# Tensor engine wait that guards a shared PSUM bank in the unrolled tail of the row pipeline

A Trainium2 kernel in raw Bass, reviewed for correctness before it was run.

## The reference

~~~python
import numpy as np
import jax
import jax.numpy as jnp
def _softmax(x, axis=-1):
    return jax.nn.softmax(x, axis=axis)
def _gelu(x):
    return jax.nn.gelu(x, approximate=True)
def _silu(x):
    return jax.nn.silu(x)
def _sigmoid(x):
    return jax.nn.sigmoid(x)
def _layernorm(x, axis=-1, eps=1e-5):
    m = jnp.mean(x, axis=axis, keepdims=True)
    v = jnp.var(x, axis=axis, keepdims=True)
    return (x - m) / jnp.sqrt(v + eps)
def _scatter_add(tgt, idx, src, axis=0):
    return tgt.at[idx].add(src)
def _segment_sum(src, seg, n):
    return jax.ops.segment_sum(src, seg, n)
kernel_name = 'mk_metaformer_d1_conv_nhwc128_115a66'
def setup_inputs(seed: int = 0):
    np.random.seed(seed)
    _w = jnp.asarray
    def _rec_inputs():
        import jax
        import jax.numpy as jnp
        _gk = jax.random.key(seed)
        x = 7.22e-05 + 1 * jax.random.normal(jax.random.fold_in(_gk, 1), (1, 256, 256, 128), jnp.float32)
        return x
    x = _rec_inputs()
    def _L0_conv_setup():
        import jax, jax.numpy as jnp
        import numpy as np
        D = 128
        C = 64
        H = 4
        L = 256
        N = 1
        EPS = 1e-05
        def _layernorm(x, gamma, beta):
            mu = jnp.mean(x, axis=-1, keepdims=True)
            var = jnp.mean(jnp.square(x - mu), axis=-1, keepdims=True)
            return (x - mu) * jax.lax.rsqrt(var + EPS) * gamma + beta
        key = jax.random.key(seed)
        ks = jax.random.split(key, 10)
        pair_rep = jax.random.normal(ks[0], (N, L, L, D), dtype=jnp.float32)
        mask = (jax.random.uniform(ks[1], (N, L, L)) < 0.9).astype(jnp.float32)
        s = 1.0 / np.sqrt(D)
        Wq = jax.random.normal(ks[2], (D, H * C), dtype=jnp.float32) * s
        Wk = jax.random.normal(ks[3], (D, H * C), dtype=jnp.float32) * s
        Wv = jax.random.normal(ks[4], (D, H * C), dtype=jnp.float32) * s
        Wb = jax.random.normal(ks[5], (D, H), dtype=jnp.float32) * s
        Wu = jax.random.normal(ks[6], (D, H * C), dtype=jnp.float32) * s
        bu = jnp.zeros((H * C,), dtype=jnp.float32)
        Wo = jax.random.normal(ks[7], (H * C, D), dtype=jnp.float32) / np.sqrt(H * C)
        bo = jnp.zeros((D,), dtype=jnp.float32)
        gamma = jnp.ones((D,), dtype=jnp.float32)
        beta = jnp.zeros((D,), dtype=jnp.float32)
        return dict(pair_rep=pair_rep, mask=mask, gamma=gamma, beta=beta, Wq=Wq, Wk=Wk, Wv=Wv, Wb=Wb, Wu=Wu, bu=bu, Wo=Wo, bo=bo)
    _L0_conv_all = _L0_conv_setup()
    _L0_conv_in = {k: v for k, v in _L0_conv_all.items() if k in ('mask', 'gamma', 'beta', 'Wq', 'Wk', 'Wv', 'Wb', 'Wu', 'bu', 'Wo', 'bo', )}
    del _L0_conv_all
    def _L0_ffn_setup():
        import jax, jax.numpy as jnp
        import numpy as np
        B, N, D, C, E, K = (8, 8192, 128, 128, 8, 2)
        key = jax.random.key(seed)
        k0, k1, k2 = jax.random.split(key, 3)
        x = jax.random.normal(k0, (B, N, D), dtype=jnp.float32)
        router_w = jax.random.normal(k1, (D, E), dtype=jnp.float32) * 0.05
        router_b = jnp.zeros((E,), dtype=jnp.float32)
        expert_w = jax.random.normal(k2, (E, D, C), dtype=jnp.float32) * (1.0 / np.sqrt(D))
        expert_b = jnp.zeros((E, C), dtype=jnp.float32)
        return {'x': x, 'router_w': router_w, 'router_b': router_b, 'expert_w': expert_w, 'expert_b': expert_b}
    _L0_ffn_all = _L0_ffn_setup()
    _L0_ffn_in = {k: v for k, v in _L0_ffn_all.items() if k in ('router_w', 'router_b', 'expert_w', 'expert_b', )}
    del _L0_ffn_all
    return {
        "x": x,
        "L0_conv_mask": _L0_conv_in["mask"],
        "L0_conv_gamma": _L0_conv_in["gamma"],
        "L0_conv_beta": _L0_conv_in["beta"],
        "L0_conv_Wq": _L0_conv_in["Wq"],
        "L0_conv_Wk": _L0_conv_in["Wk"],
        "L0_conv_Wv": _L0_conv_in["Wv"],
        "L0_conv_Wb": _L0_conv_in["Wb"],
        "L0_conv_Wu": _L0_conv_in["Wu"],
        "L0_conv_bu": _L0_conv_in["bu"],
        "L0_conv_Wo": _L0_conv_in["Wo"],
        "L0_conv_bo": _L0_conv_in["bo"],
        "L0_ffn_router_w": _L0_ffn_in["router_w"],
        "L0_ffn_router_b": _L0_ffn_in["router_b"],
        "L0_ffn_expert_w": _L0_ffn_in["expert_w"],
        "L0_ffn_expert_b": _L0_ffn_in["expert_b"],
    }
def reference(x, L0_conv_mask, L0_conv_gamma, L0_conv_beta, L0_conv_Wq, L0_conv_Wk, L0_conv_Wv, L0_conv_Wb, L0_conv_Wu, L0_conv_bu, L0_conv_Wo, L0_conv_bo, L0_ffn_router_w, L0_ffn_router_b, L0_ffn_expert_w, L0_ffn_expert_b):
    import jax
    import jax.numpy as jnp
    def _L0_conv_ref(pair_rep, mask, gamma, beta, Wq, Wk, Wv, Wb, Wu, bu, Wo, bo):
        import jax, jax.numpy as jnp
        import numpy as np
        D = 128
        C = 64
        H = 4
        L = 256
        N = 1
        EPS = 1e-05
        def _layernorm(x, gamma, beta):
            mu = jnp.mean(x, axis=-1, keepdims=True)
            var = jnp.mean(jnp.square(x - mu), axis=-1, keepdims=True)
            return (x - mu) * jax.lax.rsqrt(var + EPS) * gamma + beta
        x = _layernorm(pair_rep, gamma, beta)
        n, s, _, _ = x.shape
        q = x @ Wq * C ** (-0.5)
        q = q.reshape(n, s, s, H, C)
        k = (x @ Wk).reshape(n, s, s, H, C)
        v = (x @ Wv).reshape(n, s, s, H, C)
        dpa = jnp.einsum('nsqhc,nsvhc->nsqvh', k, q)
        pair_bias = x @ Wb
        bias = 1000000000.0 * (mask - 1.0)
        dpa = dpa + bias[:, None, :, :, None]
        attention = jax.nn.softmax(dpa + pair_bias[:, None], axis=3)
        out = jnp.einsum('nsqvh,nsvhc->nsqhc', attention, v)
        fu = jax.nn.sigmoid(x @ Wu + bu).reshape(n, s, s, H, C)
        out = out * fu
        out = out.reshape(n, s, s, H * C) @ Wo + bo
        out = out * mask[..., None]
        return out
    def _L0_ffn_ref(x, router_w, router_b, expert_w, expert_b):
        import jax, jax.numpy as jnp
        import numpy as np
        B, N, D, C, E, K = (8, 8192, 128, 128, 8, 2)
        router_probs = jax.nn.softmax(x @ router_w + router_b, axis=-1)
        top_p, top_i = jax.lax.top_k(router_probs, K)
        top_p = top_p / jnp.sum(top_p, axis=-1, keepdims=True)
        expert_out = jnp.einsum('bnd,edc->bnec', x, expert_w) + expert_b
        gathered = jnp.take_along_axis(expert_out, top_i[..., None], axis=2)
        return jnp.einsum('bnk,bnkc->bnc', top_p, gathered)
    def _gn(v, G=32, eps=1e-5):
        B_, H_, W_, C_ = v.shape
        g = v.reshape(B_, H_, W_, G, C_ // G)
        m = jnp.mean(g, axis=(1, 2, 4), keepdims=True)
        s = jnp.var(g, axis=(1, 2, 4), keepdims=True)
        return ((g - m) / jnp.sqrt(s + eps)).reshape(v.shape)
    def _ln_c(v, eps=1e-6):
        m = jnp.mean(v, axis=-1, keepdims=True)
        s = jnp.var(v, axis=-1, keepdims=True)
        return (v - m) / jnp.sqrt(s + eps)
    def _ln_t(v, eps=1e-5):
        m = jnp.mean(v, axis=-1, keepdims=True)
        s = jnp.var(v, axis=-1, keepdims=True)
        return (v - m) / jnp.sqrt(s + eps)
    def _to_tokens(v):
        B_, H_, W_, C_ = v.shape
        return v.reshape(B_, H_ * W_, C_)
    def _from_tokens(t, like):
        return t.reshape(like.shape)
    x = x + _L0_conv_ref(_ln_c(x), L0_conv_mask, L0_conv_gamma, L0_conv_beta, L0_conv_Wq, L0_conv_Wk, L0_conv_Wv, L0_conv_Wb, L0_conv_Wu, L0_conv_bu, L0_conv_Wo, L0_conv_bo)
    t = _to_tokens(x)
    t = t + _L0_ffn_ref(_ln_t(t), L0_ffn_router_w, L0_ffn_router_b, L0_ffn_expert_w, L0_ffn_expert_b)
    x = _from_tokens(t, x)
    return x
_drawn_inputs = setup_inputs
def setup_inputs(seed=0):
    import zlib
    import numpy as np
    out = dict(_drawn_inputs(seed))
    spreads = {'L0_conv_gamma': (1.0, 0.2),
     'L0_conv_beta': (0.0, 0.1),
     'L0_conv_bu': (0.0, 0.1),
     'L0_conv_bo': (0.0, 0.1),
     'L0_ffn_router_b': (0.0, 0.1),
     'L0_ffn_expert_b': (0.0, 0.1)}
    factors = {}
    for name, (base, spread) in spreads.items():
        noise = np.random.default_rng([zlib.crc32(name.encode()), seed]).standard_normal(out[name].shape)
        drawn = base * np.exp(spread * noise) if base else spread * noise
        out[name] = jnp.asarray(drawn.astype(out[name].dtype))
    for name, factor in factors.items():
        out[name] = (out[name] * factor).astype(out[name].dtype)
    return out
~~~

## The kernel before

This version deadlocked:

~~~text
DeadlockException: Deadlock detected!
simulate(): machine quiescent with 8 timeline(s) still parked — deadlock:
  core 0 I-1183: parked on SemWait { wait: SyncWait { sync_type: semaphore, id: 169, ant_name: Some("v_s_s"), wait_mode: sem_ge_imm, wait_value: Some(257), wait_reg: None }, receive_overhead_ns: 12 }
  core 0 I-1636: parked on SemWait { wait: SyncWait { sync_type: semaphore, id: 144, ant_name: Some("tt_ready"), wait_mode: sem_ge_imm, wait_value: Some(256), wait_reg: None }, receive_overhead_ns: 4 }
  core 0 I-179: parked on SemWait { wait: SyncWait { sync_type: semaphore, id: 222, ant_name: Some("out_s"), wait_mode: sem_ge_imm, wait_value: Some(256), wait_reg: None }, receive_overhead_ns: 0 }
  core 0 I-2696: parked on SemWait { wait: SyncWait { sync_type: semaphore, id: 165, ant_name: Some("tthi_s"), wait_mode: sem_ge_imm, wait_value: Some(256), wait_reg: None }, receive_overhead_ns: 7 }
  core 0 I-2698: parked on DeviceAcquire { device: Engine { engine: DVE, component: WAIT_STAGE }, role: OTHER, parts: DeviceParts { mask: 65535, mode: 0 } }
  core 0 I-2700: parked on DeviceAcquire { device: Engine { engine: DVE, component: WAIT_STAGE }, role: OTHER, parts: DeviceParts { mask: 65535, mode: 0 } }
  core 0 I-2702: parked on DeviceAcquire { device: Engine { engine: DVE, component: WAIT_STAGE }, role: OTHER, parts: DeviceParts { mask: 65535, mode: 0 } }
[cut]
~~~

Parts that the change does not touch are left out, as marked.

~~~python
from contextlib import ExitStack
import concourse.bass as bass
from concourse import mybir
ALU = mybir.AluOpType
ACT = mybir.ActivationFunctionType
F32 = mybir.dt.float32
F32R = mybir.dt.float32r
U32 = mybir.dt.uint32
def metaformer_kernel(nc, x, mask, gamma, beta, Wq, Wk, Wv, Wb, Wu, bu, Wo, bo,
                      router_w, router_b, expert_w, expert_b, eye, iota8, out):
    _, ROWS, L, D = x.shape
    HC = Wq.shape[1]
    H = Wb.shape[1]
    C = HC // H
    E = router_w.shape[1]
    P = 128
    T = L // P
    BLK = HC // P
    PAIRS = ROWS // 2
    SCALE = float(C) ** -0.5
    EPS_X, EPS_LN, EPS_T = 1e-6, 1e-5, 1e-5
    EXC = 3
# ... lines 23 to 26 left out
    with ExitStack() as ctx:
        def sb(name, shape, dt=F32):
            return ctx.enter_context(nc.sbuf_tensor(name, shape, dt))
        def sem(name):
            return ctx.enter_context(nc.semaphore(name))
        def sems(name, n):
            return [sem(f"{name}{k}") for k in range(n)]
        S = [ctx.enter_context(nc.psum_tensor(f"scores{h}", [P, 512], F32)) for h in range(H)]
        G = [ctx.enter_context(nc.psum_tensor(f"general{k}", [P, 512], F32)) for k in range(3)]
        O = ctx.enter_context(nc.psum_tensor("attended", [P, 512], F32))
        EC_BANK = (S[1], G[1])
# ... lines 38 to 53 left out
        EW = E * D + E
# ... lines 55 to 104 left out
        Y = sb("Y", [P, T, E * D])
# ... lines 106 to 157 left out
        thu_s = sem("thu_s")
        v_s_s = sem("v_s_s")
        lgt_s = sems("lgt_s", 2 * H)
        x1_s = sem("x1_s")
# ... lines 162 to 205 left out
        def one(ap, r):
            return ap[r] if isinstance(r, int) else ap[bass.ds(r, 1)].squeeze(0)
        def drive1(eng, step):
            for m in range(4):
# ... lines 210 to 221 left out
                step(j, 0, None)
                step(j, 1, None)
            for i in range(ROWS - 2, ROWS + 2):
                step(i // 2, i % 2, i)
        def stages2(i):
            return [i is None or 0 <= i + 1 - k < ROWS for k in range(4)]
        block = ctx.enter_context(nc.Block())
        @block.sync
        def _(sp):
            for k, w in enumerate((Wq, Wk, Wv, Wu)):
                sp.dma_start(stage_w[:, 0, k * HC:(k + 1) * HC], w).then_inc(w_in, 16)
            sp.dma_start(stage_w[:, 1, :].rearrange("p (e c) -> p e c", e=E),
                         expert_w.rearrange("e d c -> d e c")).then_inc(w_in, 16)
            for dst, src in ((ident[:], eye), (iota[:], iota8),
                             (gam[:], gamma.rearrange("(d a) -> d a", a=1)),
                             (bet[:], beta.rearrange("(d a) -> d a", a=1)),
                             (bo_rows[:], bo.partition_broadcast(P)),
                             (rb_rows[:], router_b.partition_broadcast(P)),
                             (eb[:], expert_b), (wb[:], Wb),
                             (wo[:], Wo.rearrange("(b p) d -> p b d", p=P))):
                sp.dma_start(dst, src).then_inc(small_in, 16)
            with nc.allow_non_contiguous_dma(reason="256 biases"):
                sp.dma_start(bu_half[:], bu.rearrange("(b p) -> p b", p=P)).then_inc(small_in, 16)
            sp.dma_start(mask_q[:], mask.rearrange("a (p t) v -> p (a t) v", t=T)).then_inc(mask_in, 16)
            def step1(j, off, m):
                if not stages1(m)[0]:
                    return
                till(sp, xn1_pool, 4 * j + off - 3)
                till(sp, xn1_act, 4 * j + off - 3)
                sp.dma_start(x1p[:, off], one(x_pair, 4 * j + off)).then_inc(pair_in[off], 16)
                if m == 3:
                    sp.wait_ge(staged, 1)
                    sp.dma_start(stage_w[:, 0, 0:E], router_w).then_inc(w_in, 16)
            drive1(sp, step1)
            for r in range(2):
                sp.dma_start(xin[:, r], x_row[r]).then_inc(x_in[r], 16)
            def step2(j, off, i):
                _, b, _, d = stages2(i)
                if b and (i is None or i + 2 < ROWS):
                    till(sp, xb_s, at(j, off) + 1)
                    sp.dma_start(xin[:, off], one(x_row, at(j, off) + 2)).then_inc(x_in[off], 16)
                if d:
                    till(sp, out_s, at(j, off) - 1)
                    sp.dma_start(one(out_row, at(j, off) - 2), outb[:, off]).then_inc(stored[off], 16)
            drive2(sp, step2)
            for k in range(2):
                sp.wait_ge(stored[k], 16 * ROWS // 2)
        @block.tensor
        def _(pe):
            def transpose(dst, src):
                return nc.tensor.transpose(dst, src, ident[:])
            pe.wait_ge(small_in, 16 * 10)
            def step1(j, off, m):
                _, _, s2, s3 = stages1(m)
                par = off % 2
                if s2:
                    n = 4 * j + off - 1
                    till(pe, xn1_pool, n)
                    till(pe, xn1_act, n)
                    till(pe, xt1_s, n - 2)
                    for r in range(2):
                        for t in range(T):
                            mm = transpose(G[par][:, (r * T + t) * P:(r * T + t + 1) * P], xn1[:, par, r, t])
                    mm.then_inc(xt1_ready, 1)
                if s3:
                    n = 4 * j + off - 2
                    till(pe, xt1_s, n)
                    till(pe, bt_s, n - 2)
                    for k in range(2 * T):
                        mm = nc.tensor.matmul(S[1 - par][:, k * H:(k + 1) * H], xt1[:, 1 - par, k * P:(k + 1) * P],
                                              wb[:], start=True, stop=True)
                    mm.then_inc(pb_ready, 1)
            drive1(pe, step1)
            pe.wait_ge(bt_s, PAIRS)
            for h in range(H):
                for a in range(T):
                    for t in range(T):
                        mm = transpose(S[h][:, (a * T + t) * P:(a * T + t + 1) * P], biasT[:, t, h, a::T])
                mm.then_inc(bt_ready, 1)
            pe.wait_ge(mask_in, 16)
            for a in range(2):
                for b in range(T):
                    mm = transpose(O[:, (a * T + b) * P:(a * T + b + 1) * P], mask_q[:, a, b::T])
            mm.then_inc(mt_ready, 1)
            pe.wait_ge(tables, 1)
            def split_product(dst, left, right, lo_left=None, lo_right=None):
                nc.tensor.matmul(dst, left[0], right[0], start=True, stop=False)
                if lo_left:
                    pe.wait_ge(*lo_left)
                nc.tensor.matmul(dst, left[1], right[0], start=False, stop=False)
                if lo_right:
                    pe.wait_ge(*lo_right)
                return nc.tensor.matmul(dst, left[0], right[1], start=False, stop=True)
            def step2(j, off, i):
                A, B, Cc, Dd = stages2(i)
                row = at(j, off)
                na, nb, nc_ = row + 2, row + 1, row
                def scores(pair):
                    if pair == 0:
                        till(pe, qhi_s, nb)
                        till(pe, khi_s, nb)
                        till(pe, qlo_s, nb)
                        till(pe, klo_s, nb)
                    if pair == 0:
                        till(pe, ya_s[0], nb - 2)
                        till(pe, yc_s[0], nb - 2)
                        till(pe, thu_s, nb)
                        till(pe, pT_s[1], nb - 1)
                    else:
                        till(pe, ya_s[1], nb - 2)
                        till(pe, yb_s[1], nb - 2)
                        till(pe, pT_s[3], nb - 1)
                    for a in range(T):
                        for kp, qp in ((0, 0), (1, 0), (0, 1)):
                            for e in range(2):
                                rows = slice(e * C, (e + 1) * C)
                                mm = nc.tensor.matmul(
                                    S[2 * pair + e][:, a * L:(a + 1) * L],
                                    k2[kp][rows, pair * L + a * P:pair * L + (a + 1) * P],
                                    q2[qp][rows, pair * L:(pair + 1) * L],
                                    start=(kp, qp) == (0, 0), stop=(kp, qp) == (0, 1))
                    mm.then_inc(sc_ready[pair], 1)
                def probs_transposed(h):
                    till(pe, prob_s[h], nb)
                    for a in range(T):
                        for t in range(T):
                            mm = transpose(S[h][:, t * L + a * P:t * L + (a + 1) * P],
                                           prob[:, h, a, t * P:(t + 1) * P])
                    mm.then_inc(pt_ready[h], 1)
                def attend(pair):
                    till(pe, pT_s[2 * pair], nb)
                    till(pe, pT_s[2 * pair + 1], nb)
                    for t in range(T):
                        for e in range(2):
                            h = 2 * pair + e
                            mm = nc.tensor.matmul(O[e * C:(e + 1) * C, pair * L:(pair + 1) * L],
                                                  v_s[:, t, h * C:(h + 1) * C], pT[:, h, t * L:(t + 1) * L],
                                                  start=t == 0, stop=t == T - 1)
                    if pair == 1:
                        mm.then_inc(pv_ready, 1)
                def project_rows(bank, w, ready, blocks=range(BLK), lo=None):
                    for b in blocks:
                        cols = slice(b * P, (b + 1) * P)
                        mm = split_product(bank[:, b * L:(b + 1) * L], [w[0][:, cols], w[1][:, cols]],
                                           [xt[0][:], xt[1][:]], lo_right=lo if b == 0 else None)
                    if b == BLK - 1:
                        mm.then_inc(ready, 1)
                def experts(bank, t, first, width, ready):
                    cols = slice(first * D, first * D + width)
                    toks = slice(t * P, (t + 1) * P)
                    split_product(bank[:, 0:width], [tt[0][:, toks], tt[1][:, toks]],
                                  [we[0][:, cols], we[1][:, cols]]).then_inc(ready, 1)
                if B:
                    scores(0)
                if A:
                    till(pe, xn_s, na)
                    till(pe, x1w_s, nc_ - 1)
                    till(pe, v_s_s, nb)
                    for t in range(T):
                        mm = transpose(G[2][:, t * P:(t + 1) * P], xn[:, 1 - off, t])
                    mm.then_inc(xt_ready, 1)
                if Cc:
                    till(pe, gated_s, nc_)
                    till(pe, yb_s[0], nc_ - 1)
                    if B:
                        till(pe, klo_s, nb)
                    for a in range(T):
                        for b in range(BLK):
                            mm = nc.tensor.matmul(G[0][:, a * D:(a + 1) * D],
                                                  gated[:, b * L + a * P:b * L + (a + 1) * P], wo[:, b, :],
                                                  start=b == 0, stop=b == BLK - 1)
                    mm.then_inc(wo_ready, 1)
                if B:
                    scores(1)
                if A:
                    till(pe, yc_s[1], nc_ - 1)
                    till(pe, qlo_s, nb)
                    till(pe, xthi_s, na)
                    project_rows(G[1], wq, q_ready, lo=(xtlo_s, na))
                if B:
                    probs_transposed(0)
                    probs_transposed(1)
                if A:
                    if B:
                        till(pe, pT_s[0], nb)
                    project_rows(S[0], wu, u_ready)
                    if Cc:
                        till(pe, x1_s, nc_)
                    else:
                        till(pe, klo_s, nb)
                    project_rows(G[0], wk, k_ready, blocks=range(1))
                if B:
                    till(pe, gated_s, nb - 1)
                    till(pe, v_s_s, nb)
                    attend(0)
                if Cc:
                    till(pe, tn_s, nc_)
                    if A:
                        till(pe, xtf_s, na)
                    else:
                        till(pe, v_s_s, nb)
                        till(pe, x1w_s, nc_ - 1)
                    for t in range(T):
                        mm = transpose(G[2][:, t * P:(t + 1) * P], tn[:, t])
                    mm.then_inc(tt_ready, 1)
                if B:
                    probs_transposed(2)
                    probs_transposed(3)
                if A:
                    project_rows(G[0], wk, k_ready, blocks=range(1, BLK))
                if Cc:
                    till(pe, tthi_s, nc_)
                    till(pe, ttlo_s, nc_)
                    if B:
                        till(pe, pT_s[1], nb)
                    experts(S[1], 0, 2 * EXC, 2 * D + E, ec_ready[0])
                    if A:
                        till(pe, qlo_s, na)
                    experts(G[1], 1, 2 * EXC, 2 * D + E, ec_ready[1])
                if B:
                    attend(1)
                if A:
                    if Cc:
                        till(pe, ttlo_s, nc_)
                    else:
                        till(pe, xtf_s, na)
                    for t in range(T):
                        toks = slice(t * P, (t + 1) * P)
                        mm = split_product(G[2][:, t * HC:(t + 1) * HC], [xt[0][:, toks], xt[1][:, toks]],
                                           [wv[0][:], wv[1][:]])
                    mm.then_inc(v_ready, 1)
                if Cc:
                    if A:
                        till(pe, thu_s, na)
                    elif B:
                        till(pe, pT_s[0], nb)
                    experts(S[0], 0, 0, EXC * D, ea_ready[0])
                    if A:
                        till(pe, klo_s, na)
                    else:
                        till(pe, x1_s, nc_)
                    experts(G[0], 0, EXC, EXC * D, eb_ready[0])
                    till(pe, wt_s, nc_)
                    if A:
                        till(pe, v_s_s, na)
                    else:
                        till(pe, ttlo_s, nc_)
                    for t in range(T):
                        mm = transpose(G[2][0:E, t * P:(t + 1) * P], wt[:, t])
                    mm.then_inc(wT_ready, 1)
                    if B:
                        till(pe, pT_s[2], nb)
                    experts(S[2], 1, 0, EXC * D, ea_ready[1])
                    if B:
                        till(pe, pT_s[3], nb)
                    experts(S[3], 1, EXC, EXC * D, eb_ready[1])
                    till(pe, wT_s, nc_)
                    for a in range(T):
                        mm = nc.tensor.matmul(G[2][:, a * D:(a + 1) * D], wT[:, a * P:(a + 1) * P], eb[:],
                                              start=True, stop=True)
                    mm.then_inc(wb_ready, 1)
            drive2(pe, step2)
        @block.scalar
        def _(act):
            def step1(j, off, m):
                _, s1, s2, _ = stages1(m)
                par = off % 2
                if s1:
                    n = 4 * j + off
                    till(act, nb1_s, n)
                    till(act, xt1_ready, n - 2)
                    for t in range(T):
                        last = nc.scalar.activation(xn1[:, 1 - par, 1, t], x1p[:, (off + 3) % 4, 1, t], ACT.Identity,
                                                    bias=ln1[:, 1 - par, 1, 1, t:t + 1],
                                                    scale=ln1[:, 1 - par, 1, 0, t:t + 1])
                    last.then_inc(xn1_act, 1)
                if s2:
                    n = 4 * j + off - 1
                    till(act, xt1_ready, n)
                    till(act, pb_ready, n - 2)
                    nc.scalar.activation(xt1[:, par], G[par][:], ACT.Identity, bias=bet[:], scale=gam[:])\
                        .then_inc(xt1_s, 1)
            act.wait_ge(small_in, 16 * 10)
            drive1(act, step1)
            act.wait_ge(tables, 1)
            def step2(j, off, i):
                A, B, Cc, Dd = stages2(i)
                row = at(j, off)
                na, nb, nc_ = row + 2, row + 1, row
                def exps(h, a):
                    till(act, lgt_s[2 * h + a], nb)
                    till(act, rsum_s[h], nb - 1)
                    ex = nc.scalar.activation(prob[:, h, a], prob[:, h, a], ACT.Exp, scale=-1.0,
                                              bias=neg_max[:, h, a:a + 1], accum_out=sums[:, h, a:a + 1])
                    if a == T - 1:
                        ex.then_inc(exp_s[h], 1)
                def probs_out(h):
                    till(act, pt_ready[h], nb)
                    till(act, pv_ready, nb - 1)
                    nc.scalar.copy(pT[:, h], S[h][:]).then_inc(pT_s[h], 1)
                if A:
                    till(act, xt_ready, na)
                    till(act, xtlo_s, na - 1)
                    nc.scalar.activation(xt_f[:], G[2][:, 0:L], ACT.Identity, bias=bet[:], scale=gam[:])\
                        .then_inc(xtf_s, 1)
                if B:
                    exps(0, 0)
                    exps(0, 1)
                    exps(1, 0)
                    exps(1, 1)
                    exps(2, 0)
                    probs_out(0)
                    probs_out(1)
                    exps(2, 1)
                    exps(3, 0)
                if A:
                    till(act, q_ready, na)
                    till(act, sc_ready[1], nb)
                    nc.scalar.copy(q2[0][:], G[1][:]).then_inc(qhi_s, 1)
                if B:
                    exps(3, 1)
                if A:
                    till(act, u_ready, na)
                    till(act, gated_s, nc_)
                    for b in range(BLK):
                        last = nc.scalar.activation(th_u[:, 1 - off, b * L:(b + 1) * L], S[0][:, b * L:(b + 1) * L],
                                                    ACT.Tanh, bias=bu_half[:, b:b + 1], scale=0.5)
                    last.then_inc(thu_s, 1)
                if Cc:
                    till(act, tt_ready, nc_)
                    till(act, eb_ready[1], nc_ - 1)
                    nc.scalar.copy(tt[0][:], G[2][:, 0:L]).then_inc(tthi_s, 1)
                if B:
                    probs_out(2)
                    probs_out(3)
                if A:
                    till(act, k_ready, na)
                    nc.scalar.copy(k2[0][:], G[0][:]).then_inc(khi_s, 1)
                if Cc:
                    till(act, gap_s, nc_)
                    nc.scalar.activation(th_g[:], gap[:], ACT.Tanh, scale=0.5).then_inc(thg_s, 1)
                if A:
                    till(act, v_ready, na)
                    till(act, pv_ready, nb)
                    nc.scalar.copy(v_s[:].rearrange("p t c -> p (t c)"), G[2][:]).then_inc(v_s_s, 1)
                if Cc:
                    till(act, wT_ready, nc_)
                    till(act, wb_ready, nc_ - 1)
                    nc.scalar.copy(wT[:], G[2][0:E, 0:L]).then_inc(wT_s, 1)
            drive2(act, step2)
        @block.vector
        def _(dve):
            V = nc.vector
            V.memset(neg_half[:], -0.5).then_inc(consts, 1)
            dve.wait_ge(small_in, 16 * 10)
            V.tensor_scalar(bu_half[:], bu_half[:], 0.5, None, ALU.mult).then_inc(scaled, 1)
            V.tensor_scalar(wo[:], wo[:], 0.5, None, ALU.mult).then_inc(scaled, 1)
            dve.wait_ge(w_in, 16 * 5)
            V.tensor_scalar(stage_w[:, 0, 0:HC], stage_w[:, 0, 0:HC], -SCALE, None, ALU.mult).then_inc(scaled, 1)
            dve.wait_ge(scaled, 3)
            for k, w in enumerate((wq, wk, wv, wu)):
                V.tensor_copy(w[0][:], stage_w[:, 0, k * HC:(k + 1) * HC]).then_inc(hi_made, 1)
            V.tensor_copy(we[0][:, 0:E * D], stage_w[:, 1, :]).then_inc(hi_made, 1)
            dve.wait_ge(hi_made, 5)
            for k, w in enumerate((wq, wk, wv, wu)):
                lo = V.tensor_tensor(w[1][:], stage_w[:, 0, k * HC:(k + 1) * HC], w[0][:].bitcast(F32), ALU.subtract)
            lo.then_inc(staged, 1)
            V.tensor_tensor(we[1][:, 0:E * D], stage_w[:, 1, :], we[0][:, 0:E * D].bitcast(F32),
                            ALU.subtract).then_inc(staged, 1)
            def step1(j, off, m):
                s0, s1, _, s3 = stages1(m)
                par = off % 2
                n = 4 * j + off + 1
                if s0:
                    till(dve, pair_in[off], (j + 1) * 16)
                    till(dve, mv1_s, n - 2)
                    for k in range(4):
                        last = V.bn_stats(bn1[:, par, k], x1p[:, off, k // 2, k % 2])
                    last.then_inc(bn1_s, 1)
                if s1:
                    till(dve, rs1_s, n - 1)
                    V.scalar_tensor_tensor(ln1[:, 1 - par, :, 1, :],
                                           mv1[:, 1 - par, :, 0].rearrange("p (r t) -> p r t", r=2),
                                           -1.0, ln1[:, 1 - par, :, 0, :], ALU.mult, ALU.mult).then_inc(nb1_s, 1)
                if s0:
                    till(dve, nb1_s, n - 2)
                    till_alone(dve, bn1_s, n)
                    for k in range(4):
                        last = V.bn_aggr(mv1[:, par, k], bn1[:, par, k])
                    last.then_inc(mv1_s, 1)
                if s1:
                    till(dve, nb1_s, n - 1)
                    V.tensor_copy(ln_table[:, bass.ds(2 * (n - 2), 2), :],
                                  ln1[:, 1 - par].rearrange("p r k t -> p r (k t)")).then_inc(tab_s, 1)
                if s3:
                    till(dve, pb_ready, n - 3)
                    V.tensor_copy(biasT[:, :, :, bass.ds(2 * (n - 4), 2)],
                                  S[1 - par][:, 0:2 * T * H].rearrange("p (r t h) -> p t h r", r=2, t=T))\
                        .then_inc(bt_s, 1)
                if s0:
                    till(dve, mv1_s, n)
# ... lines 623 to 793 left out
        def _(pool):
            Q = nc.gpsimd
# ... lines 796 to 818 left out
            def normalise(j, off, par, n):
                row = n - 1
                till(pool, x_in[par], 16 * (j + (off + 2) // 2) + 16)
                till_alone(pool, xn_s, n - 1)
                src = ln_table[:, row, :] if isinstance(row, int) else ln_table[:, bass.ds(row, 1), :].squeeze(1)
                Q.tensor_copy(ln_row[:], src).then_inc(lnrow_s, 1)
                till(pool, lnrow_s, n)
# ... lines 826 to 830 left out
            def step2(j, off, i):
# ... lines 832 to 861 left out
                if B:
                    till_alone(pool, bom_s, nb - 1)
                    mrow = maskT[:].rearrange("p s a t -> p (s a) t")
                    src = mrow[:, row, :] if isinstance(row, int) else mrow[:, bass.ds(row, 1), :].squeeze(1)
                    Q.tensor_copy(m_row[:], src).then_inc(mrow_s, 1)
                    till(pool, mrow_s, nb)
# ... lines 868 to 877 left out
_INS = ['x', 'L0_conv_mask', 'L0_conv_gamma', 'L0_conv_beta', 'L0_conv_Wq', 'L0_conv_Wk', 'L0_conv_Wv', 'L0_conv_Wb',
        'L0_conv_Wu', 'L0_conv_bu', 'L0_conv_Wo', 'L0_conv_bo', 'L0_ffn_router_w', 'L0_ffn_router_b',
        'L0_ffn_expert_w', 'L0_ffn_expert_b']
def kernel(**inputs):
# ... lines 882 to 888 left out
    given["iota8"] = _np.tile(_np.arange(8, dtype=_np.float32), (128, 1))
    arrays, args = {}, []
    for name, a in given.items():
        arrays[f"in_{name}_dram"] = a
        args.append(nc.dram_tensor(f"in_{name}_dram", a.shape, _mybir.dt.from_np(a.dtype), kind="ExternalInput").ap())
    args.append(nc.dram_tensor("out_0_dram", given["x"].shape, _mybir.dt.float32, kind="ExternalOutput").ap())
# ... lines 895 to 898 left out
~~~

## The change

The kernel runs a four-stage pipeline over 256 rows, with hand-written semaphores between the engines. In its last steps the early stages are switched off while the MoE stage still finishes the final row. The edit sets the v_s_s count that the tensor engine waits for before it transposes tn into G[2]. The count follows the attention row while that stage runs, and the MoE row once it has ended.

~~~diff
--- before.py
+++ after.py
@@ -418,9 +418,9 @@
                     till(pe, tn_s, nc_)
                     if A:
                         till(pe, xtf_s, na)
                     else:
-                        till(pe, v_s_s, nb)
+                        till(pe, v_s_s, nb if B else nc_)
                         till(pe, x1w_s, nc_ - 1)
                     for t in range(T):
                         mm = transpose(G[2][:, t * P:(t + 1) * P], tn[:, t])
                     mm.then_inc(tt_ready, 1)
~~~

## The check

The check is the build for the chip, then a run in the instruction-level simulator with its race detector on. The run must end, and the outputs must be finite and agree with the reference within bounds. The ways it can end:

A. it passes
B. a data race: two accesses to the same memory (SBUF, PSUM or DRAM) that nothing orders, a PSUM bank conflict among them
C. a semaphore race: a wait that different increments can meet, or an increment or clear that is not ordered with a wait and can change what the wait sees
D. deadlock or hang: instructions wait on each other for ever, whether the build finds the cycle, the simulator stops, or the run times out
E. NaN or inf turns up in an output or on the way
F. wrong values: finite, but they differ from the reference by more than the check allows
G. a read of memory that was never written or still holds another tile's data, or an access out of bounds
H. the build refuses the kernel: no space, an operand or instruction that the hardware rules do not allow, or a check of the builder such as low-precision accumulation
I. the chip stops the program with an error

## The review, before the run

**Where the changed line is emitted.** `stages2(i)` makes A, B, Cc and Dd true for i+1, i, i-1 and i-2 inside 0..255. The loop body uses `i is None`, so all four are true there and the `if A:` arm is taken. The `else` arm with Cc true therefore exists only at i=255 and i=256, both unrolled.

**Counts.** `v_s_s` is incremented once per A stage by ACT, 256 times in all; the last is at i=254.
- i=255: B is true, nb=256, and the wait is met.
- i=256: the old wait was nb=257, which nothing could reach. That is the reported park of I-1183. The new wait is nc_=256, and it is met.

The other listed parks follow from that one. ACT waits for `tt_ready` 256, DVE for `tthi_s` 256, and SP for `out_s` 256, which is its i=257 store.

**PE waits after the edit, i=256.**
- `tn_s` 256 had already been passed when the old run stopped.
- `x1w_s` 255, `tthi_s` and `ttlo_s` 256 follow from row 255's own transposes.
- `x1_s` 256 follows from `wo_ready`, issued earlier in this step.
- `wt_s` 256 needs `ec_ready`, and both of those experts calls come before it.
- `wT_s` 256 needs `wT_ready`, which is issued before it.
- The remaining nb and na waits sit under `if B` or `if A`, or in `else` arms that use nc_.
- At i=257 PE and ACT do nothing.

**ACT, i=256.** `tt_ready` 256, `eb_ready[1]` 255, `gap_s` 256, `wT_ready` 256 and `wb_ready` 255 are all reachable.

**SP.** The last `out_s` wait is 256. `stored[k]` ends at 16*128=2048 for each parity, matching the final wait.

**G[2], the bank behind the edit.** Row 255's v was copied out at i=254. PE then waited `till(pe, v_s_s, na)` before the wT transposes of that same step. At i=255 the bank held tt, then wT, then the bias product. `wT_s` 255 was waited on before the product, and `x1w_s` 255 appears to cover its reader. Lowering the count to 256 at i=256 loses no needed order. Later uses in that step wait for `ttlo_s` 256 and `wT_s` 256.

**Score banks and G[1] in the tail.** With B false, `scores` no longer waits for `ya_s`, `yb_s[1]` or `yc_s[0]`. The experts writes at i=256 need the row-254 reads finished, count 255.
- G[0] has a direct `yb_s[0]` wait for 255.
- S[0], S[1] and G[1] rely on DVE program order behind `yb_s[0]`, `x1w_s`, `tn_s` or `ttlo_s`.
- S[2] and S[3] are also behind `wt_s` 256.

DVE retires in order, and in earlier steps its reads must finish before the next row's scores. These chains should hold. G[1] at i=255 already leans on a similar chain, because the `yc_s[1]` wait sits under `if A`. The DVE text is omitted, so this cannot be closed by a quoted line.

**PSUM accumulation.** Each column group in a score bank finishes its three products before the next `start`. In `attend`, the two heads use partitions 0–63 and 64–127, which are different quadrants. The Trainium skill's page on PSUM gives the cleared region as one bank over the written quadrants, so neither head clears the other's bits.

**Shapes and numerics.** The third experts bank takes 2*128+8=264 columns from 768, ending at EW=1032. The widest matmul output is 384 fp32, within one bank. Operand layouts are unchanged. Products use high and low parts with three terms, which protects top-2 selection. Negated q weights match the Exp with `scale=-1.0`. The earlier run stopped before its outputs could be compared, so the values rest on reading alone.

**Least trust.** The omitted DVE and Pool code for i=256 and 257 deserves the least. A second count indexed by a finished stage could hide there, or a Y or PSUM reuse ordered only by a stage that has ended. DVE reached the `tthi_s` wait of row 255, so only what follows it is untested.

Chances: A 0.63, B 0.13, C 0.03, D 0.11, E 0.01, F 0.06, G 0.01, H 0.01, I 0.01.

Forecast: A.

## The result

The version passed the check.

## Why

**The count.** The two versions differ in one expression, so the pair of runs decides this part. `step2` runs unrolled for i = 254 to 257 (`for i in range(ROWS - 2, ROWS + 2)`), with counts na=i+2, nb=i+1 and nc_=i. The edited `else` arm, with `Cc` true and `A` false, is emitted at i=255 and i=256 only.

ACT increments `v_s_s` once per step in which `A` is true, last at i=254, so it ends at 256. At i=256 the old line asked for nb=257. The earlier run shows exactly that: I-1183 parked on `v_s_s` with `wait_value: Some(257)`. No other `v_s_s` wait shown can reach 257, since the rest sit under `if A` or `if B`, where the count is at most 256. The new line asks for nb=256 at i=255 and nc_=256 at i=256.

**The chain behind it.** In PE's code for i=256 the wait stands before `mm.then_inc(tt_ready, 1)`.
- ACT's `till(act, tt_ready, nc_)` at 256 stands before its `tthi_s` increment.
- DVE was parked on `tthi_s` 256.
- SP was parked on `out_s` 256, the i=257 store.

With the first wait met, the run ended, so no other tail wait asks for a count its semaphore never reaches.

**Why the smaller count costs no order in G[2].** At i=254 both `A` and `Cc` are true, and PE executes `till(pe, v_s_s, na)` with na=256 before the wT transposes. PE therefore already knows that the last v has left G[2], and the edited wait adds nothing at i=255 or i=256.

At i=256 the bank last held row 254's transposed weights and then its bias product.
- `till(pe, wT_s, nc_)` at i=255 covered ACT's copy of the weights.
- `till(pe, x1w_s, nc_ - 1)`, 255 at i=256, stands before the new transposes. Its name and place suggest that it covers the product's reader, which is in a part left out.
- Inside the step, `ttlo_s` 256 precedes the wT transposes and `wT_s` 256 precedes the product.

**Banks whose usual guards are off.** With `B` false, `scores` does not run, so its waits on `ya_s`, `yb_s[1]` and `yc_s[0]` are gone at i=256. G[1]'s `till(pe, yc_s[1], nc_ - 1)` sits under `if A` and is gone from i=255 on. The experts matmuls at i=256 then write S[0] to S[3] and G[1] behind `tthi_s` and `ttlo_s`, S[2] and S[3] also behind `wt_s`, and for the rest they lean on DVE's order. G[0] has its own `till(pe, yb_s[0], nc_ - 1)`. The pass with the race detector on shows that these accesses were ordered in that run. Which DVE line orders each is not settled by the code shown.

**Nearby changes.** These are argued from the code and not run.
- na in place of nc_ would ask for 258 at i=256 and hang in the same place.
- Dropping the neighbouring `x1w_s` wait would remove the wait that appears to cover the product's reader. Whether `tn_s` also orders that reader is not settled by the code shown.
- By the i=254 argument, dropping the edited wait itself should change nothing.

**What the evidence leaves open.** The earlier run stopped before any comparison, so only the pass speaks for the values. It does not separate the high/low product scheme from the other numerics. Neither run tests the redundancy argument.

## On a chip

The simulator pass does not itself show that every PSUM hand-off holds on a chip: the Trainium skill's page on PSUM says that two engines touching the same bank and quadrant at once raise an error and can corrupt data, even at disjoint columns. The tail's reuse of the score banks is the place to watch, because the DVE code that orders it is left out above. No chip run is shown.

## The review in hindsight

The forecast was right. The deciding step was to find the only steps that emit the edited arm and to put numbers in: "the last is at i=254", then "the old wait was nb=257, which nothing could reach" against "The new wait is nc_=256, and it is met." It then did not stop at the first repaired wait. It walked PE, ACT and SP through i=256 and i=257 for another count tied to a finished stage.

It also cited the `till(pe, v_s_s, na)` wait at i=254, which shows that the lower count gives up no order. It could have gone one step further and said that the edited wait is redundant in both steps.

Two small flaws: "`wt_s` 256 needs `ec_ready`" is stated as fact, though the code that increments `wt_s` is left out. And `x1w_s` 255 is said to follow from row 255's own transposes, but PE waits for it before those transposes, so it has to come from the step before. The review did mark the DVE and Pool tail as its least trusted place, which fits.

## What to carry to other kernels

When pipeline stages switch off in an unrolled tail, evaluate every wait there with numbers and compare it with the total its producer will ever reach; a count indexed by a finished stage can run past that total, and the wait then hangs. After lowering such a count, look for an earlier wait on the same in-order engine that already gives the order, and list which waits guard the buffer once the finished stage's own waits are gone. Follow the other parked engines back to the first unmeetable wait before looking for a second cause.
